# A change to a kernel

A Trainium2 kernel in raw Bass for eight cores. Each change is traced through the code before it is run; then its result is given, and at the end why.

## The inputs

From the reference program:

~~~python
kernel_name = 'mk_prb_d1_jaxref_r4_0fa56d'
~~~

The reference program's inputs, by name, type and shape, before any split over the cores:

~~~text
L0_attn_hidden_states: float32 [1, 2048, 512]
L0_attn_Wq: float32 [512, 512]
L0_attn_Wk: float32 [512, 512]
L0_attn_Wv: float32 [512, 512]
L0_attn_Wo: float32 [512, 512]
L0_attn_Wg1: float32 [16, 512]
L0_attn_Wg2: float32 [512, 16]
L0_attn_o_norm_weight: float32 [16]
L0_ffn_A: float32 [8, 64, 512]
L0_ffn_B: float32 [8, 512, 64]
L0_ffn_Wr: float32 [8, 512]
L0_ffn_br: float32 [8]
~~~

## The kernel

This version passes the check below. Parts that the changes do not touch are left out, as marked.

~~~python
from contextlib import ExitStack
import numpy as np
import concourse.bass as bass
from concourse import mybir
CORES = 8
P = 128
S = 2048
D = 512
NH = 32
HD = 16
HH = HD // 2
CH = 64
NCH = S // CH
# ... lines 14 to 16 left out
KT = D // P
ST = S // P
BW = 512
NB = S // BW
NQ = S // CORES
QT = NQ // P
VW = HD + 1
NPART = 3
SLOTS = 6
KR = SLOTS * HD
PART_ROWS = ((0, 3 * HD), (3 * HD, 5 * HD), (5 * HD, 6 * HD))
RING = 4
HB = 4
NHB = NH // HB
# ... lines 31 to 41 stand in the diff
AX = mybir.AxisListType
Q_AT = {"C": 0, "D": CH, "B": 2 * CH, "A": 3 * CH}
KEYS = {"A": (192, 512), "B": (128, 1024), "C": (64, 1536), "D": (0, 2048)}
RUN0 = [("B", i) for i in range(2)] + [("C", i) for i in range(3)]
RUN1 = [("A", 0)] + [("D", i) for i in range(4)]
NP_ = len(RUN0)
assert all(KEYS[q][1] == BW * sum(1 for r in RUN0 + RUN1 if r[0] == q) for q in "ABCD")
# ... lines 49 to 58 left out
GROUPS = [[[1, 2], [3, 4]], [[5, 0, 9], [6, 7, 10]], [[8, 11, 12, 13], [14, 15]]]
NG = len(GROUPS)
# ... lines 61 to 77 left out
TURN_BANK = 6
# ... lines 79 to 92 left out
def unit_width(u):
    return BW if UNITS[u][0] else NQ
# ... lines 95 to 97 left out
def merge_after(h):
    if h in (NH - HB, NH):
        return h // HB - 1
    if HB < h < NH - HB and h % HB == 2:
        return h // HB - 1
    return None
assert [merge_after(_h) for _h in range(NH + 1) if merge_after(_h) is not None] == list(range(NHB))
def gates_at(h):
    bt = (h + 7) // HB
    return bt if (h + 7) % HB == 0 and 2 <= bt < NHB else None
S1_USES = []
for _h in range(NH):
    for _n in range(NP_):
        if _n == 2 and _h >= 2 and gates_at(_h - 2) is not None:
            S1_USES.append(("gates", gates_at(_h - 2)))
        S1_USES.append((_h, _n))
def s1_at(h, n):
    return S1_USES.index((h, n))
MISC_USES = [("low rank", 0), ("km turned", 0), ("km ordered", 0), ("logits", 0), ("km turned", 1), ("km ordered", 1), ("gates", 0), ("gates", 1), ("masks", 0),
             ("max", 0)]
for _h in range(NH + 1):
    if 1 <= _h + 1 < NH:
        MISC_USES.append(("max", _h + 1))
    if merge_after(_h) is not None:
# ... lines 122 to 124 left out
def masks_at(h):
    return misc_at("masks", 0) if h < HB else misc_at("max", h - 2)
def rows_of(h):
    return (h, h + 2) if h and HB <= h + 2 < NH else (h,)
def build(nc, x, xt, xq, wqkv, wlr, wg2, wo, wa, wb, onorm, br, rope, ropeq, krows, cbias, fut, perm, identf, identb, tri,
          own, pick, sel, means, out):
    q_parts = nc.dram_tensor("q_parts", (NPART, NH, HD, NQ), BF16, kind="Internal").ap()
    k_parts = nc.dram_tensor("k_parts", (NPART, NH, HD, S), BF16, kind="Internal").ap()
    m_parts = nc.dram_tensor("m_parts", (NH, HD, NPART, NCH), BF16, kind="Internal").ap()
# ... lines 134 to 136 left out
    with ExitStack() as ctx:
        def sb(name, shape, dt):
            return ctx.enter_context(nc.sbuf_tensor(name, shape, dt))
        def sem(name):
            return ctx.enter_context(nc.semaphore(name))
        ps = ctx.enter_context(nc.psum_tensor("ps", [P, 8, BW], F32))
# ... lines 143 to 145 left out
        def carve(stage, words):
            at = place[stage]
            place[stage] = at + words
            assert place[stage] <= ARENA, (stage, place)
            return arena[:, at:at + words]
        xh = sb("xh", [P, 2, KT, BW], F32R)
        xl = sb("xl", [P, 2, KT, BW], F32R)
        wh = sb("wh", [P, 2, KT, D], F32R)
        wl = sb("wl", [P, 2, KT, D], F32R)
        xnq = sb("xnq", [P, KT, NQ], F32)
        idf = sb("idf", [P, P], F32)
# ... lines 157 to 162 left out
        lr = sb("lr", [P, NQ], F32)
# ... lines 164 to 166 left out
        qstack = sb("qstack", [P, NH, NQ], BF16)
        mstack = sb("mstack", [P, NH, NCH], BF16)
        maskq = sb("maskq", [P, NH, QT, NCH], BF16)
        raw = vall[:, 0:2 * KT * D].rearrange("p (w k n) -> p w k n", w=2, k=KT)
        tokens = qstack[:].rearrange("p h c -> p (h c)").bitcast(F32).rearrange("p (s t d) -> p s t d", s=2, d=D)
        x_sb, xt_sb = tokens[:, 0], tokens[:, 1]
        early = vall[:, 2 * KT * D:4 * KT * D].rearrange("p (s t d) -> p s t d", s=2, d=D)
# ... lines 174 to 178 left out
        wq_sb = carve("A", KT * D).rearrange("p (k n) -> p k n", k=KT)
# ... lines 180 to 183 left out
        csq = carve("A", 2 * NQ).rearrange("p (k c) -> p k c", k=2)
# ... lines 185 to 196 left out
        wg2_sb = carve("A", D)
# ... lines 198 to 205 left out
        stage = carve("B", 2 * HB * NQ).rearrange("p (s c) -> p s c", s=2 * HB)
        sq_first = carve("B", KT * NQ)
        hw = sq_first.rearrange("p (t n) -> p t n", t=QT)
        assert place["B"] == KT * D + 4 * 2 * BW
        sig = carve("B", KT * NQ).rearrange("p (k c) -> p k c", k=KT)
        merged = carve("B", 2 * NQ).rearrange("p (s c) -> p s c", s=2)
        GW = NCH + TOPK
        gate = carve("B", HB * QT * GW).rearrange("p (h t c) -> p h t c", h=HB, t=QT)
        ghit = carve("B", HB * QT * GW).rearrange("p (h t c) -> p h t c", h=HB, t=QT)
        top8 = carve("B", HB * QT * 8).rearrange("p (h t c) -> p h t c", h=HB, t=QT)
# ... lines 216 to 218 left out
        means_sb = carve("B", 2 * 32).rearrange("p (s k) -> p s k", s=2)
        onorm_sb = carve("B", 2)
        scratch = carve("B", 1)
        norm = carve("B", QT * NH).rearrange("p (t n) -> p t n", t=QT)
        wo_sb = carve("B", KT * D).rearrange("p (k n) -> p k n", k=KT)
        xres = carve("B", QT * D).rearrange("p (t d) -> p t d", t=QT)
        u_sb = carve("B", KT * NQ).rearrange("p (k c) -> p k c", k=KT)
        assert place["B"] >= 8704 + 2 * NPART * BW
        wb_sb = carve("B", KT * D).rearrange("p (k n) -> p k n", k=KT)
        esum = carve("B", QT * D).rearrange("p (t d) -> p t d", t=QT)
        hm = stage[:, 0:KT, :]
# ... lines 230 to 237 stand in the diff
        woh, wol = wh[:, 1], wl[:, 1]
        zh, zl = xh[:, 1, :, 0:NQ], xl[:, 1, :, 0:NQ]
        ld_x = [sem(f"ld_x{i}") for i in range(NB)]
        ld_xt = [sem(f"ld_xt_{i}") for i in range(2)]
        ld_xt0 = [sem(f"ld_xt0_{i}") for i in range(KT)]
        mean_set = sem("mean_set")
        w_mean = sem("w_mean")
# ... lines 245 to 297 left out
        s1_read = sem("s1_read")
# ... lines 299 to 301 left out
        exp_done = sem("exp_done")
# ... lines 303 to 311 left out
        hm_done = sem("hm_done")
        g_done = sem("g_done")
        sig_done = sem("sig_done")
        e_done = sem("e_done")
        e_read = sem("e_read")
        res_ready = sem("res_ready")
        sq_done = sem("sq_done")
# ... lines 319 to 331 stand in the diff
        wo_high = sem("wo_high")
        wo_split = sem("wo_split")
        o_done = sem("o_done")
        o_read = sem("o_read")
        st_o = sem("st_o")
        def pbank(u, half):
            return ps[:, 2 + (2 * u + half) % 4, 0:unit_width(u)]
        S1 = [ps[:, b, :] for b in range(2)]
        def s2_pair(i):
            b = 2 + 2 * (i % 2)
            return ps[:, b:b + 2, :].rearrange("p b c -> p (b c)")
        PV = ps[:, 6, 0:NQ]
        MISC = ps[:, 7, :]
        MISCB = MISC.bitcast(BF16)
        block = ctx.enter_context(nc.Block())
        def lowest(ops, eng, v):
# ... lines 348 to 350 left out
            ops.tensor_tensor(parts[:, v % 4, :, 2, 0:wd], rot[:, v % 4, :, 0:wd], parts[:, v % 4, :, 1, 0:wd],
                              ALU.subtract).then_inc(lo_done, 1)
        def residual(ops, eng, v):
# ... lines 354 to 358 left out
            ops.tensor_tensor(rot[:, v % 4, :, 0:wd], rot[:, v % 4, :, 0:wd], parts[:, v % 4, :, 0, 0:wd],
                              ALU.subtract).then_inc(res_done, 1)
        def masked(ops, eng, bt):
            eng.wait_ge(tk_step, 3 * bt + 3)
            mq = maskq[:, HB * bt:HB * bt + HB, :, :]
            ops.tensor_scalar(mq, ghit[:, :, :, 0:NCH], HIT, MASK, ALU.is_lt, ALU.mult).then_inc(mk_step, 1)
            eng.wait_ge(mk_step, bt + 1)
            ops.tensor_tensor(mq, mq, fut_sb[:].unsqueeze(1).broadcast_to((P, HB, QT, NCH)), ALU.add).then_inc(mask_ready, 1)
        @block.sync
        def _(sp):
# ... lines 369 to 382 left out
            sp.dma_start(idf[:], identf).then_inc(ld_id, 16)
# ... lines 384 to 390 left out
            sp.dma_start(wg2_sb[0:HD, :], wg2).then_inc(ld_gate, 16)
# ... lines 392 to 401 left out
            def load_parts(dst, src, done):
                for a, (r0, r1) in enumerate(PART_ROWS):
                    n = (r1 - r0) // HD
                    sp.dma_start(dst[r0:r1], src[a].unsqueeze(1).broadcast_to((HD, n) + tuple(src.shape[2:]))).then_inc(done, 16)
# ... lines 406 to 430 left out
            def load_means(g):
                sp.wait_ge(st_km[g], 16)
                for a, (r0, r1) in enumerate(PART_ROWS):
                    n = (r1 - r0) // HD
# ... lines 435 to 437 left out
            def load_queries(g):
                for s, n in slot_uses(0, g):
                    sp.wait_ge(st_part[s], 32 * n)
                for r0, r1 in PART_ROWS:
                    n = (r1 - r0) // HD
# ... lines 443 to 454 left out
            sp.dma_start(kstack[KR:P, :, :], krows.unsqueeze(1).broadcast_to((NCH, RING, S))).then_inc(ld_rows, 16)
# ... lines 456 to 474 left out
            sp.dma_start(xres, xqr).then_inc(ld_res, 16)
            for dst, src in ((sel_sb, sel), (means_sb, means), (onorm_sb, onorm), (wo_sb, wo)):
                sp.dma_start(dst, src).then_inc(ld_b, 16)
            for h in range(NH - RING):
                sp.wait_ge(s2_done, NG * (h + 1))
                load_stack(h + RING)
            for t in range(QT):
                sp.wait_ge(o_read, t + 1)
                sp.dma_start(outr[:, t, :], osb[:, t, :]).then_inc(st_o, 16)
            sp.wait_ge(st_o, 16 * QT)
        @block.tensor
        def _(pe):
# ... lines 487 to 549 left out
            def v_tile(t):
                n, at = t // 4, t % 4 * P
# ... lines 552 to 575 left out
            def gate_products(dst, bt):
                for r in range(HB):
                    for t in range(QT):
                        h, at = HB * bt + r, (QT * r + t) * NCH
# ... lines 580 to 582 left out
            def first_gates(bt):
                misc_free("gates", bt)
                pe.wait_ge(ld_m[0], 96)
                gate_products(MISC, bt).then_inc(misc_done, 1)
            def gates(bt):
                i = s1_at("gates", bt)
                wait(pe, s1_read, i - 1)
# ... lines 590 to 593 left out
            def first_masks():
                pe.wait_ge(mask_ready, 1)
                misc_free("masks", 0)
                for h in range(HB):
                    for t in range(QT):
                        at = (QT * h + t) * P
                        mm = pe.transpose(MISCB[KR:P, at:at + P], maskq[:, h, t, :], idb[:], tile_position=(0, KR))
                mm.then_inc(misc_done, 1)
            def max_rows(h):
                heads = rows_of(h)
                pe.wait_ge(mask_ready, heads[-1] // HB + 1)
                pe.wait_ge(mx_ready, h + 1)
                misc_free("max", h)
                for n, i in enumerate(heads):
                    for t in range(QT):
                        at = (QT * n + t) * P
                        mm = pe.transpose(MISCB[KR:P, at:at + P], maskq[:, i, t, :], idb[:], tile_position=(0, KR))
                mm.then_inc(misc_done, 1)
            def merge(bt):
                pe.wait_ge(pv_read, HB * (bt + 1))
# ... lines 614 to 618 left out
            def piece(h, n):
                i = s1_at(h, n)
                wait(pe, s1_read, i - 1)
# ... lines 622 to 626 left out
                for quad in range(4):
                    q, r = (RUN0, RUN1)[quad // 2][n]
                    at, o = 32 * quad, S1[i % 2][32 * quad:32 * quad + 32, :]
# ... lines 630 to 632 left out
                for quad in range(4):
                    at, o = 32 * quad, S1[i % 2][32 * quad:32 * quad + 32, :]
# ... lines 635 to 637 left out
            def scores(h, g):
                i = NG * h + g
                wait(pe, exp_done, i - 1)
# ... lines 641 to 652 left out
            def values(h, g):
                i = NG * h + g
                pe.wait_ge(exp_done, i + 1)
# ... lines 656 to 662 left out
            def turn_means(g):
                pe.wait_ge(ks_done, key_sums_before(UNITS.index((1, g, NB - 1)) + 1))
                misc_free("km turned", g)
                for i in range(2 * g, 2 * g + 2):
                    mm = pe.transpose(MISC[0:NCH, i * P:(i + 1) * P], ksum[:, i, :], idf[:])
                mm.then_inc(misc_done, 1)
            def order_means(g):
                misc_free("km ordered", g)
                for i in range(2 * g, 2 * g + 2):
                    mm = pe.matmul(MISC[:, i * NCH:(i + 1) * NCH], kmT[0:NCH, i * P:(i + 1) * P], perm_sb[0:NCH, :],
# ... lines 673 to 677 left out
            def gate_factor():
                pe.wait_ge(proj_read, NU)
                pe.wait_ge(ld_gate, 32)
                for j in range(KT):
                    pe.matmul(ps[:, 2 + j // 2, (j % 2) * NQ:(j % 2 + 1) * NQ], wg2_sb[0:HD, j * P:(j + 1) * P], lr[0:HD, :],
# ... lines 683 to 728 left out
            def expert(t):
# ... lines 730 to 732 left out
                for k in range(KT):
                    if t == 0:
                        pe.wait_ge(wa_split, k + 1)
                    for a, b in ((xnh, wah), (xnh, wal), (xnl, wah)):
                        mm = pe.matmul(ps[:, 2 + t, :], a[:, k, t * P:(t + 1) * P], b[:, k, :],
                                       start=(k == 0 and a is xnh and b is wah), stop=(k == KT - 1 and a is xnl))
                mm.then_inc(h_done, 1)
            def turn_hidden(t):
                pe.wait_ge(hw_done, t + 1)
                for j in range(KT):
                    mm = pe.transpose(ps[:, 4 + t, j * P:(j + 1) * P], hw[:, t, j * P:(j + 1) * P], idf[:])
                mm.then_inc(ht_done, 1)
            def expert_output(t, k):
# ... lines 746 to 748 left out
                mm = pe.matmul(ps[:, 4 + t, :], hm[:, k, t * P:(t + 1) * P], wb_sb[:, k, :], start=(k == 0), stop=(k == KT - 1))
# ... lines 750 to 766 left out
            expert_output(0, 3)
            max_rows(0)
            piece(1, 1)
            expert_output(1, 0)
            piece(1, 2)
            expert_output(1, 1)
            piece(1, 3)
# ... lines 774 to 810 stand in the diff
                if h + 2 < NH:
                    piece(h + 2, 0)
                if h >= 1:
                    values(h - 1, 1)
                if h + 2 < NH:
# ... lines 816 to 821 stand in the diff
                    scores(h, 1)
                    scores(h, 2)
                if h + 2 < NH:
                    piece(h + 2, 2)
                if h + 1 < NH:
# ... lines 827 to 837 stand in the diff
                    piece(h + 2, 4)
                if merge_after(h) is not None:
# ... lines 840 to 853 stand in the diff
                act.wait_ge(ln_step, 3 * n + 3)
                nc.scalar.activation(rstd[:, n, :], rstd[:, n, :], ACT.Sqrt).then_inc(ln_sqrt, 1)
            def token_high(b, k):
                if b == 0:
                    act.wait_ge(ld_xt0[k], 16)
                else:
                    act.wait_ge(ld_xt[b % 2], 16 * ((b + 1) // 2))
                if b > 1 and k == 0:
                    act.wait_ge(v_done, 4 * (b - 1))
                nc.scalar.copy(xh[:, b % 2, k, :], xt_of(b)[:, k, :]).then_inc(xh_done, 1)
            def weight_high(k):
                act.wait_ge(w_centred, k + 1)
                nc.scalar.copy(wh[:, 0, k, :], raw[:, 0, k, :]).then_inc(wh_done, 1)
            def query_rows():
                act.wait_ge(tp_done, 1)
                turned = ps[:, TURN_BANK:TURN_BANK + 2, :].rearrange("p b (k c) -> p (b k) c", c=NQ)
                nc.scalar.copy(xnq[:, :, 0:CH], turned[:, :, CH:2 * CH])
                nc.scalar.copy(xnq[:, :, CH:2 * CH], turned[:, :, 0:CH])
                nc.scalar.copy(xnq[:, :, 2 * CH:NQ], turned[:, :, 2 * CH:NQ]).then_inc(xnq_ready, 1)
            def v_copy(t):
# ... lines 874 to 878 left out
                nc.scalar.activation(v4[:, :, t, 0:HD], ps[:, V_BANKS[t % len(V_BANKS)], :].rearrange("p (h d) -> p h d", h=NH),
                                     ACT.Copy, scale=rstd[:, t // 4, t % 4:t % 4 + 1]).then_inc(v_read, 1)
            def high(u):
# ... lines 882 to 885 left out
                nc.scalar.copy(parts[:, u % 4, :, 0, 0:wd], rot[:, u % 4, :, 0:wd]).then_inc(hi_done, 1)
            def middle(u):
                wd = unit_width(u)
                act.wait_ge(res_done, u + 1)
                nc.scalar.copy(parts[:, u % 4, :, 1, 0:wd], rot[:, u % 4, :, 0:wd]).then_inc(mid_done, 1)
            act.wait_ge(mean_set, 1)
            nc.scalar.activation(mv[:, 0, 0:1], mean_sb[:, 0:1], ACT.Sqrt).then_inc(sqrt_loaded, 1)
# ... lines 893 to 896 left out
            for i in range(2):
                act.wait_ge(w_centred, KT + i + 1)
                nc.scalar.copy(wh[:, 1, 2 * i:2 * i + 2, :].rearrange("p k n -> p (k n)"),
# ... lines 900 to 932 left out
            nc.scalar.copy(lr[0:24, :], MISC[0:24, 0:NQ]).then_inc(misc_read, 1)
            def turned_means(g):
                act.wait_ge(misc_done, misc_at("km turned", g) + 1)
                nc.scalar.copy(kmT[0:NCH, 2 * g * P:(2 * g + 2) * P], MISC[0:NCH, 2 * g * P:(2 * g + 2) * P]).then_inc(misc_read, 1)
# ... lines 937 to 948 left out
            nc.scalar.copy(xnh, xnq[:]).then_inc(xn_high, 1)
            v_copy(10)
            v_copy(11)
            nc.scalar.copy(wah, wa_sb).then_inc(wa_high, 1)
            act.wait_ge(rt_step, 3)
            nc.scalar.activation(lexp, lexp, ACT.Exp).then_inc(rt_exp, 1)
            for i in range(2):
                act.wait_ge(g_done, 2 * i + 2)
                nc.scalar.activation(sig[:, 2 * i:2 * i + 2, :].rearrange("p k c -> p (k c)"), ps[:, 2 + i, :],
# ... lines 958 to 960 left out
            def first_mask_rows():
                act.wait_ge(misc_done, misc_at("masks", 0) + 1)
                nc.scalar.copy(qstack[KR:P, 0:HB, :].rearrange("p h c -> p (h c)"), MISCB[KR:P, :]).then_inc(misc_read, 1)
            def max_rows(h):
                act.wait_ge(misc_done, misc_at("max", h) + 1)
                heads = rows_of(h)
                nc.scalar.copy(qstack[KR:P, h:heads[-1] + 1:2, :],
                               MISCB[KR:P, 0:NQ * len(heads)].rearrange("p (h c) -> p h c", c=NQ)).then_inc(misc_read, 1)
            def hidden(i):
                act.wait_ge(ht_done, i + 1)
                nc.scalar.copy(hm[:, :, i * P:(i + 1) * P], ps[:, 4 + i, :].rearrange("p (k c) -> p k c", k=KT)).then_inc(hm_done, 1)
            def expert_sums(t):
                act.wait_ge(e_done, t + 1)
                nc.scalar.copy(esum[:, t, :], ps[:, 4 + t, :]).then_inc(e_read, 1)
            first_mask_rows()
            act.wait_ge(b_init, 1)
            nc.scalar.activation(scratch, idf[:, 0:1], ACT.Exp)
# ... lines 978 to 982 left out
            def exponential(h, g):
                i = NG * h + g
                act.wait_ge(s2_done, i + 1)
                wait(act, pv_done, i - PROBS + 1)
                nc.scalar.activation(prob[:, i % PROBS, 0:WIDTH[g]], s2_pair(i)[:, 0:WIDTH[g]], ACT.Exp,
                                     scale=float(HD) ** -0.5).then_inc(exp_done, 1)
            def evacuate(h):
                act.wait_ge(pv_done, NG * (h + 1))
                if h >= 2 * HB:
                    act.wait_ge(misc_done, misc_at("merge", h // HB - 2) + 1)
                nc.scalar.copy(stage[:, h % (2 * HB), :], PV).then_inc(pv_read, 1)
# ... lines 994 to 1007 stand in the diff
                if h and merge_after(h - 1) is not None:
                    merged_rows(merge_after(h - 1))
# ... lines 1010 to 1016 stand in the diff
                    max_rows(h + 1)
# ... lines 1018 to 1033 stand in the diff
                dve.wait_ge(w_mean, 1)
                nc.vector.tensor_tensor(raw[:, 0, k, :], raw[:, 0, k, :], ps[:, W_MEAN[0], :], ALU.subtract).then_inc(w_centred, 1)
            def centre_pair(i):
                dve.wait_ge(w_mean, 2)
                nc.vector.tensor_tensor(raw[:, 1, 2 * i:2 * i + 2, :], raw[:, 1, 2 * i:2 * i + 2, :],
                                        ps[:, W_MEAN[1], :].unsqueeze(1).broadcast_to((P, 2, D)), ALU.subtract).then_inc(w_centred, 1)
            def statistics(n):
                dve.wait_ge(ld_x[n], 16)
                for t in range(4):
                    cp = nc.vector.bn_stats(stats[:, t, :], x_of(n)[:, t, :])
                cp.then_inc(ln_step, 1)
                dve.wait_ge(ln_step, 3 * n + 1)
                for t in range(4):
                    cp = nc.vector.bn_aggr(mv[:, t, :], stats[:, t, :])
                cp.then_inc(ln_step, 1)
                dve.wait_ge(ln_step, 3 * n + 2)
                nc.vector.tensor_scalar(rstd[:, n, :], mv[:, :, 1], LN_EPS, None, ALU.add).then_inc(ln_step, 1)
            def inverse_deviations(n):
                dve.wait_ge(ln_sqrt, n + 1)
                nc.vector.reciprocal(rstd[:, n, :], rstd[:, n, :]).then_inc(ln_inv, 1)
            def normalise_queries():
                dve.wait_ge(ln_inv, 1)
                for t in range(QT):
                    cp = nc.vector.tensor_scalar(x_sb[:, t, :], x_sb[:, t, :], mv[:, t, 0:1], rstd[:, 0, t:t + 1],
                                                 ALU.subtract, ALU.mult)
                cp.then_inc(xq_ready, 1)
            def fold(n):
                dve.wait_ge(ld_rope[n % 2], 16 * (n // 2 + 1))
                dve.wait_ge(spread_done, n + 1)
                nc.vector.tensor_tensor(cs[:, n % 2], cs[:, n % 2], ps[:, ROW_BANK, :].unsqueeze(1).broadcast_to((P, 2, BW)),
                                        ALU.mult).then_inc(folded, 1)
            def route():
# ... lines 1066 to 1069 left out
                nc.vector.tensor_tensor(
                    lg[:, :, 0:NE], MISC[:, 0:48].rearrange("p (t r) -> p t r", t=QT)[:, :, 16:16 + NE],
                    br_sb.unsqueeze(1).broadcast_to((P, QT, NE)), ALU.add).then_inc(misc_read, 1)
# ... lines 1073 to 1075 left out
                for t in range(QT):
                    cp = nc.vector.match_replace(lghit[:, t, :], lmax8[:, t, :], lg[:, t, :], HIT)
                cp.then_inc(rt_step, 1)
                nc.vector.tensor_tensor(lexp, lg[:, :, 0:NE], lmax8[:, :, 0:1].broadcast_to((P, QT, NE)),
                                        ALU.subtract).then_inc(rt_step, 1)
            def route_weight():
                dve.wait_ge(rt_exp, 1)
                nc.vector.tensor_reduce(lsum, lexp, AX.X, ALU.add).then_inc(rt_step, 1)
                dve.wait_ge(rt_step, 4)
                nc.vector.tensor_scalar(lsum, lsum, float(RANK), None, ALU.mult).then_inc(rt_step, 1)
                dve.wait_ge(rt_step, 5)
                nc.vector.reciprocal(lsum, lsum).then_inc(rt_step, 1)
                dve.wait_ge(rt_step, 6)
                nc.vector.scalar_tensor_tensor(out=ew[:], in0=lghit[:, :, 0:NE], scalar=HIT,
                                               in1=lsum.unsqueeze(2).broadcast_to((P, QT, NE)),
                                               op0=ALU.is_equal, op1=ALU.mult).then_inc(rt_step, 1)
            def weight_low(k):
                dve.wait_ge(wh_done, k + 1)
                nc.vector.tensor_tensor(wl[:, 0, k, :], raw[:, 0, k, :], wh[:, 0, k, :].bitcast(F32), ALU.subtract).then_inc(wl_done, 1)
            def token_low(b, k):
                n = KT * b + k
                dve.wait_ge(xh_done, n + 1)
                nc.vector.tensor_tensor(xl[:, b % 2, k, :], xt_of(b)[:, k, :], xh[:, b % 2, k, :].bitcast(F32),
                                        ALU.subtract).then_inc(x_split, 1)
            def rotate(u):
# ... lines 1101 to 1112 left out
                nc.vector.tensor_tensor(pr[:, 0], lo, cos, ALU.mult)
                nc.vector.tensor_tensor(pr[:, 1], hi, sin, ALU.mult)
                nc.vector.tensor_tensor(pr[:, 2], lo, sin, ALU.mult)
                nc.vector.tensor_tensor(pr[:, 3], hi, cos, ALU.mult).then_inc(proj_read, 1)
            def key_sums(v):
                w, g, n = UNITS[v]
                dve.wait_ge(rot_done, v + 1)
                nc.vector.tensor_reduce(ksum[:, 2 * g:2 * g + 2, 8 * n:8 * n + 8],
                                        rot[:, v % 4].rearrange("p a (c k) -> p a c k", k=CH), AX.X,
                                        ALU.add).then_inc(ks_done, 1)
            nc.vector.memset(mean_sb, 1.0 / D).then_inc(mean_set, 1)
# ... lines 1124 to 1166 left out
            def split_means(g):
                at = misc_at("km ordered", g)
                dve.wait_ge(misc_done, at + 1)
                here = slice(2 * g, 2 * g + 2)
                sums = MISC[:, 2 * g * NCH:(2 * g + 2) * NCH].rearrange("p (i c) -> p i c", i=2)
                nc.vector.tensor_scalar(kmp[:, here, 0, :], sums, 1.0 / CH, None, ALU.mult).then_inc(km_step, 1)
                dve.wait_ge(km_step, 4 * g + 1)
                nc.vector.scalar_tensor_tensor(out=kmean[:, here, :], in0=sums, scalar=1.0 / CH, in1=kmp[:, here, 0, :],
                                               op0=ALU.mult, op1=ALU.subtract).then_inc(km_step, 1)
                nc.vector.scalar_tensor_tensor(out=kmp[:, here, 1, :], in0=sums, scalar=1.0 / CH, in1=kmp[:, here, 0, :],
                                               op0=ALU.mult, op1=ALU.subtract).then_inc(misc_read, 1)
                dve.wait_ge(km_step, 4 * g + 2)
                dve.wait_ge(misc_read, at + 1)
                nc.vector.tensor_tensor(kmp[:, here, 2, :], kmean[:, here, :], kmp[:, here, 1, :], ALU.subtract).then_inc(km_step, 2)
# ... lines 1181 to 1189 left out
            nc.vector.tensor_tensor(xnl, xnq[:], xnh.bitcast(F32), ALU.subtract).then_inc(xn_split, 1)
            nc.vector.memset(gate[:, :, :, NCH:GW], SENT)
            dve.wait_ge(ld_const, 16 * 6)
            def biased(bt):
                if bt < 2:
                    i, done, read, src = misc_at("gates", bt), misc_done, misc_read, MISC
                else:
                    i, done, read = s1_at("gates", bt), s1_done, s1_read
# ... lines 1198 to 1200 left out
                nc.vector.tensor_tensor(gate[:, :, :, 0:NCH], src[:, 0:HB * QT * NCH].rearrange("p (h t c) -> p h t c", h=HB, t=QT),
                                        cbias_sb[:].unsqueeze(1).broadcast_to((P, HB, QT, NCH)), ALU.add).then_inc(read, 1)
            def largest(bt, r):
                if r == 0 and bt < 2:
                    dve.wait_ge(misc_read, misc_at("gates", bt) + 1)
                elif r == 0:
                    dve.wait_ge(s1_read, s1_at("gates", bt) + 1)
                for t in range(QT):
                    cp = nc.vector.max(top8[:, r, t, :], gate[:, r, t, 0:NCH])
                if r == HB - 1:
                    cp.then_inc(tk_step, 1)
            def chosen(bt, r):
# ... lines 1213 to 1217 left out
                for t in range(QT):
                    cp = nc.vector.match_replace(ghit[:, r, t, :], top8[:, r, t, :], gate[:, r, t, :], HIT)
                if r == HB - 1:
                    cp.then_inc(tk_step, 1)
            def piece(h, n):
                i = s1_at(h, n)
                dve.wait_ge(s1_done, i + 1)
                nc.vector.tensor_reduce(mxp[:, h % 2, n:n + 1], S1[i % 2], AX.X, ALU.max).then_inc(s1_read, 1)
            def maxima_own(h):
                dve.wait_ge(s1_read, s1_at(h, NP_ - 1) + 1)
                nc.vector.tensor_tensor(mxs, mxp[:, h % 2, :].unsqueeze(1).broadcast_to((P, QT, NP_)), pick_sb[:],
                                        ALU.add).then_inc(mx_step, 1)
# ... lines 1230 to 1233 left out
            def weigh(t):
                dve.wait_ge(h_done, t + 1)
                dve.wait_ge(rt_step, 7)
                nc.vector.tensor_tensor(hw[:, t, :].rearrange("p (e r) -> p e r", e=NE),
                                        ps[:, 2 + t, :].rearrange("p (e r) -> p e r", e=NE),
                                        ew[:, t, :].unsqueeze(2).broadcast_to((P, NE, RANK)), ALU.mult).then_inc(hw_done, 1)
            for bt in range(2):
                biased(bt)
                for r in range(HB):
                    largest(bt, r)
                for r in range(HB):
# ... lines 1245 to 1248 left out
            dve.sem_inc(b_init, 1)
            weigh(0)
            weigh(1)
            for n in range(NP_):
                piece(0, n)
            maxima_own(0)
            piece(1, 0)
# ... lines 1256 to 1273 stand in the diff
                nc.vector.tensor_copy(stage[:, h % (2 * HB), :], PV).then_inc(pv_read, 1)
            for h in range(NH + 1):
                if h + 2 < NH:
                    piece(h + 2, 0)
                if h + 1 < NH:
                    maxima_own(h + 1)
                if h + 2 < NH:
# ... lines 1281 to 1283 left out
                bt, step = (h + 7) // HB, (h + 7) % HB
                gating = 2 <= bt < NHB
                if gating and step == 0:
                    biased(bt)
                if gating:
                    for r in range(2 * (step % 2), 2 * (step % 2) + HB // 2):
                        if step < 2:
                            largest(bt, r)
                        else:
                            chosen(bt, r)
                for n in range(2, NP_):
                    if h + 2 < NH:
                        piece(h + 2, n)
# ... lines 1297 to 1322 stand in the diff
                pool.wait_ge(wh_done, KT + i + 1)
                nc.gpsimd.tensor_tensor(wl[:, 1, 2 * i:2 * i + 2, :].rearrange("p k n -> p (k n)"),
                                        raw[:, 1, 2 * i:2 * i + 2, :].rearrange("p k n -> p (k n)"),
                                        wh[:, 1, 2 * i:2 * i + 2, :].rearrange("p k n -> p (k n)").bitcast(F32),
                                        ALU.subtract).then_inc(wlv_done, 1)
            pool.wait_ge(wlv_done, 2)
            pool.wait_ge(wl_done, KT)
            pool.wait_ge(x_split, 2 * KT)
            pool.wait_ge(ln_step, 3 + 1)
            nc.gpsimd.memset(v4[:, :, :, HD:VW], 1.0).then_inc(ones_set, 1)
            def rotation_sums(u):
# ... lines 1334 to 1337 left out
                nc.gpsimd.tensor_tensor(rot[:, u % 4, 0, 0:wd], pr[:, 0], pr[:, 1], ALU.subtract)
                nc.gpsimd.tensor_tensor(rot[:, u % 4, 1, 0:wd], pr[:, 2], pr[:, 3], ALU.add).then_inc(rot_done, 1)
# ... lines 1340 to 1364 left out
            for k in range(KT):
                nc.gpsimd.tensor_tensor(wal[:, k, :], wa_sb[:, k, :], wah[:, k, :].bitcast(F32), ALU.subtract).then_inc(wa_split, 1)
# ... lines 1367 to 1370 left out
            nc.gpsimd.tensor_tensor(xres, xres, esum, ALU.add).then_inc(res_ready, 1)
            def gated(bt):
# ... lines 1373 to 1377 left out
                nc.gpsimd.tensor_tensor(merged[:, e, :], merged[:, e, :], onorm_sb[:, e:e + 1].broadcast_to((P, NQ)),
                                        ALU.mult).then_inc(u_step, 1)
                pool.wait_ge(u_step, bt + j + 1)
                if e == 0:
                    nc.gpsimd.tensor_tensor(u_sb[:, j, :], merged[:, e, :], sig[:, j, :], ALU.mult).then_inc(u_done, 1)
                else:
                    nc.gpsimd.tensor_tensor(merged[:, e, :], merged[:, e, :], sig[:, j, :], ALU.mult).then_inc(u_step, 1)
                    pool.wait_ge(u_step, bt + j + 2)
                    nc.gpsimd.tensor_tensor(u_sb[:, j, :], u_sb[:, j, :], merged[:, e, :], ALU.add).then_inc(u_done, 1)
            for bt in range(2, NHB):
                masked(nc.gpsimd, pool, bt)
                if bt >= 3:
                    gated(bt - 3)
                if bt == 2:
                    pool.wait_ge(ld_b, 16 * 4)
                    pool.wait_ge(v_done, ST)
# ... lines 1394 to 1401 stand in the diff
    import concourse.bacc as bacc
    from concourse.bass_utils import run_bass_kernel_spmd
    bf = ml_dtypes.bfloat16
    def tiled(w):
        return np.ascontiguousarray(w.reshape(KT, P, -1).transpose(1, 0, 2))
    x = np.asarray(L0_attn_hidden_states).reshape(NCH, CH, D)
    halves = np.arange(D).reshape(2, 16, 2, HH).transpose(0, 2, 1, 3).reshape(-1)
# ... lines 1409 to 1411 left out
    inv = (np.float32(1.0) / np.float32(10000.0) ** (np.arange(0, HD, 2, dtype=np.float32) / np.float32(HD))).astype(np.float32)
    after = np.arange(CH)[None, :] > np.arange(CH)[:, None]
    tri = np.tile(np.where(after, MASK, 0.0), (2, 1)).astype(bf)
    full, none, late = np.full((CH, CH), MASK), np.zeros((CH, CH)), np.where(after.T, MASK, 0.0)
    own = np.stack([np.block([[full, late], [late, none]]),
                    np.block([[late, full], [none, late]])], axis=1).astype(bf)
# ... lines 1418 to 1426 left out
    for e in range(2):
        for r in range(4):
            sel[32 * r:32 * r + HD, e, HD * e:HD * e + HD] = np.eye(HD)
            sel[32 * r + HD, e, HD - HD * e:2 * HD - HD * e] = 1.0
            means[32 * r + HD * e:32 * r + HD * e + HD, e, 2 * r + e] = 1.0 / HD
            means[32 * r + HD - HD * e, e, 2 * r + e] = RMS_EPS
            onorm[32 * r + HD * e:32 * r + HD * e + HD, e] = np.asarray(L0_attn_o_norm_weight).reshape(HD)
    rows = np.arange(D).reshape(KT, 2, HB, HD).transpose(0, 2, 1, 3).reshape(-1)
    shared = {
        "wqkv": wqkv, "wlr": wlr, "wg2": np.ascontiguousarray(np.asarray(L0_attn_Wg2).T[:, rows]),
        "wo": tiled(np.asarray(L0_attn_Wo).T[rows]), "wa": tiled(np.asarray(L0_ffn_A).reshape(NE * RANK, D).T),
        "wb": tiled(np.asarray(L0_ffn_B).transpose(0, 2, 1).reshape(NE * RANK, D)),
# ... lines 1439 to 1447 left out
    for c in range(CORES):
# ... lines 1449 to 1458 left out
        maps.append({
            "x": np.ascontiguousarray(x[keys].reshape(S, D)), "xt": tiled(x[keys].reshape(S, D).T), "xq": np.ascontiguousarray(x[mine].reshape(NQ, D)),
# ... lines 1461 to 1468 left out
    out = nc.dram_tensor("out", (NQ, D), F32, kind="ExternalOutput").ap()
    build(nc, *args, out)
    r = run_bass_kernel_spmd(nc, maps, core_ids=list(range(CORES)))
    y = np.empty((NCH, CH, D), np.float32)
    for c in range(CORES):
        y[queries[c]] = r.results[c]["out"].reshape(QT * 2, CH, D)
    return y.reshape(1, S, D)
~~~

## The check

Each version is built for the chip and then run in the instruction-level simulator with its race detector on. The run must end, and the outputs must be finite and agree with the reference within bounds. A version can fail by a data race, a semaphore race, a deadlock, NaN or inf, wrong values, a read of memory that it has not written, or a refusal by the build. The simulator fills memory that was never written with NaN and refuses most reads of bytes that still belong to an earlier tile.

## Change 1, to the kernel above

~~~diff
--- before.py
+++ after.py
@@ -31,11 +31,13 @@
 NEG = -1e30
 MASK = -float(2 ** 46)
 SENT = 3.0e38
+RSQRT_GUESS = 0x5f3759df
 HIT = 2.0e38
 RMS_EPS = 1e-6
 LN_EPS = 1e-5
 F32 = mybir.dt.float32
 BF16 = mybir.dt.bfloat16
+I32 = mybir.dt.int32
 F32R = mybir.dt.float32r
 ALU = mybir.AluOpType
 ACT = mybir.ActivationFunctionType
@@ -230,8 +232,7 @@
         late = qstack[:].rearrange("p h c -> p (h c)").bitcast(F32)
         sq_at = [sq_first[:, NQ * i:NQ * (i + 1)] for i in range(NHB // 2)] + [late[:, NQ * i:NQ * (i + 1)] for i in range(NHB // 2)]
         z = late[:, KT * NQ:2 * KT * NQ].rearrange("p (k c) -> p k c", k=KT)
-        wide = late[:, 3 * KT * NQ:3 * KT * NQ + QT * D].rearrange("p (t n) -> p t n", t=QT)
-        ms_sb = late[:, 2 * KT * NQ:2 * KT * NQ + NQ]
+        newton = late[:, 3 * KT * NQ:3 * KT * NQ + 3 * QT * NH].rearrange("p (s t n) -> p s t n", s=3, t=QT)
         osb = late[:, 2 * KT * NQ:2 * KT * NQ + QT * D].rearrange("p (t d) -> p t d", t=QT)
         wah, wal = xh[:, 0], xl[:, 0]
         xnh, xnl = wh[:, 0, :, 0:NQ], wl[:, 0, :, 0:NQ]
@@ -319,13 +320,14 @@
         u_step = sem("u_step")
         u_done = sem("u_done")
         ms_done = sem("ms_done")
-        ms_read = sem("ms_read")
-        ms_turned = sem("ms_turned")
-        sqrt_done = sem("sqrt_done")
+        root_done = sem("root_done")
+        root_step = sem("root_step")
         sqrt_loaded = sem("sqrt_loaded")
-        norm_step = sem("norm_step")
         norm_done = sem("norm_done")
         wide_done = sem("wide_done")
+        last_step = sem("last_step")
+        last_high = sem("last_high")
+        last_split = sem("last_split")
         z_done = sem("z_done")
         z_high = sem("z_high")
         z_split = sem("z_split")
@@ -774,37 +776,47 @@
             expert_output(1, 2)
             piece(1, 4)
             expert_output(1, 3)
-            def mean_squares(batches):
-                pe.wait_ge(sq_done, max(batches) + 1)
-                for bt in batches:
-                    r = 32 * (bt // 2)
-                    mm = pe.matmul(ps[r:r + 32, 1, 0:NQ], means_sb[:, bt % 2, :], sq_at[bt], start=(bt % 2 == 0),
-                                   stop=(bt % 2 == 1), tile_position=(0, r))
+            def wide_at(j):
+                b, at = ((0, 0), (0, NQ), (1, NQ), (3, 0))[j]
+                return ps[:, b, at:at + NQ]
+            def first_mean_squares():
+                pe.wait_ge(s1_read, len(S1_USES))
+                pe.wait_ge(sq_done, 2 * (KT - 1))
+                for t in range(QT):
+                    for j in range(KT - 1):
+                        for e in range(2):
+                            at = NH * t + 2 * HB * j
+                            mm = pe.matmul(ps[:, 1, at:at + 2 * HB], sq_at[2 * j + e][:, t * P:(t + 1) * P], means_sb[:, e, 0:2 * HB],
+                                           start=(e == 0), stop=(e == 1))
                 mm.then_inc(ms_done, 1)
-            def turn_squares(i):
-                pe.wait_ge(ms_read, i + 1)
-                rows = 32 * (KT - 1 + i)
+            def last_mean_squares():
+                pe.wait_ge(sq_done, NHB)
+                pe.wait_ge(exp_done, NG * NH - 1)
                 for t in range(QT):
-                    mm = pe.transpose(ps[:, i, NQ + t * P:NQ + t * P + rows], ms_sb[0:rows, t * P:(t + 1) * P],
-                                      idf[0:rows, 0:rows])
-                mm.then_inc(ms_turned, 1)
+                    for e in range(2):
+                        at = NH * t + 2 * HB * (KT - 1)
+                        mm = pe.matmul(ps[:, 2, at:at + 2 * HB], sq_at[NHB - 2 + e][:, t * P:(t + 1) * P], means_sb[:, e, 0:2 * HB],
+                                       start=(e == 0), stop=(e == 1))
+                mm.then_inc(ms_done, 1)
             def widen(j):
                 pe.wait_ge(norm_done, 1 if j < KT - 1 else 2)
-                if j == 2:
-                    pe.wait_ge(exp_done, NG * NH)
                 for t in range(QT):
-                    mm = pe.matmul(ps[:, 2 + j, t * P:(t + 1) * P],
-                                   wide[:, t, P * j:P * j + P], idf[:], start=True, stop=True)
+                    mm = pe.transpose(wide_at(j)[:, t * P:(t + 1) * P],
+                                      norm[:, t, 2 * HB * j:2 * HB * j + 2 * HB].unsqueeze(2).broadcast_to((P, 2 * HB, HD)), idf[:])
                 mm.then_inc(wide_done, 1)
-            def output(j):
-                pe.wait_ge(wo_split, 1)
-                pe.wait_ge(z_split, j + 1)
-                for t in range(QT):
-                    for a, b in ((zh, woh), (zh, wol), (zl, woh)):
-                        mm = pe.matmul(ps[:, 6 * t, :], a[:, j, t * P:(t + 1) * P], b[:, j, :], start=(j == 0 and a is zh and b is woh),
-                                       stop=(j == KT - 1 and a is zl))
-                    if j == KT - 1:
-                        mm.then_inc(o_done, 1)
+            def output(j, t):
+                if j == 0:
+                    pe.wait_ge(wo_split, 1)
+                    pe.wait_ge(z_done, KT - 1)
+                if j < KT - 1:
+                    pe.wait_ge(z_split, j + 1)
+                else:
+                    pe.wait_ge(last_split, 1)
+                for a, b in ((zh, woh), (zh, wol), (zl, woh)):
+                    mm = pe.matmul(ps[:, t, :], a[:, j, t * P:(t + 1) * P], b[:, j, :], start=(j == 0 and a is zh and b is woh),
+                                   stop=(j == KT - 1 and a is zl))
+                if j == KT - 1:
+                    mm.then_inc(o_done, 1)
             for h in range(NH + 1):
                 if h < NH:
                     scores(h, 0)
@@ -816,6 +828,10 @@
                     piece(h + 2, 1)
                 if h >= 1:
                     values(h - 1, 2)
+                if h == NH - 2:
+                    first_mean_squares()
+                if h == NH:
+                    output(0, 0)
                 if gates_at(h) is not None:
                     gates(gates_at(h))
                 if h < NH:
@@ -827,11 +843,9 @@
                     max_rows(h + 1)
                 if h + 2 < NH:
                     piece(h + 2, 3)
-                if h == NH - 2:
-                    pe.wait_ge(s1_read, len(S1_USES))
-                    mean_squares([0, 2, 4, 6, 1, 3, 5])
                 if h == NH - 1:
-                    turn_squares(0)
+                    for j in range(KT - 1):
+                        widen(j)
                 if h < NH:
                     values(h, 0)
                 if h + 2 < NH:
@@ -840,14 +854,14 @@
                     merge(merge_after(h))
                 if h == HB - 1:
                     pe.wait_ge(ld_b, 16 * 4)
-            mean_squares([NHB - 1])
-            for j in range(KT - 1):
-                widen(j)
-            turn_squares(1)
-            output(0)
+            output(0, 1)
+            last_mean_squares()
+            output(1, 0)
             widen(KT - 1)
-            for j in range(1, KT):
-                output(j)
+            output(1, 1)
+            for j in range(2, KT):
+                for t in range(QT):
+                    output(j, t)
         @block.scalar
         def _(act):
             def deviations(n):
@@ -994,14 +1008,15 @@
             def merged_rows(bt):
                 act.wait_ge(misc_done, misc_at("merge", bt) + 1)
                 nc.scalar.activation(sq_at[bt], MISC[:, 0:NQ], ACT.Square).then_inc(sq_done, 1)
+                if bt == NHB - 1:
+                    return
                 wait(act, u_done, bt - 1)
                 nc.scalar.copy(merged[:, bt % 2, :], MISC[:, 0:NQ]).then_inc(misc_read, 1)
-            def roots(i):
-                act.wait_ge(ms_turned, i + 1)
-                quarters = slice(0, KT - 1) if i == 0 else slice(KT - 1, KT)
-                turned = ps[:, i, NQ:2 * NQ].rearrange("p (t j n) -> p t j n", t=QT, n=32)
-                nc.scalar.activation(norm.rearrange("p t (j n) -> p t j n", j=KT)[:, :, quarters, :],
-                                     turned[:, :, quarters, 0:2 * HB], ACT.Sqrt).then_inc(sqrt_done, 1)
+            def last_roots():
+                act.wait_ge(ms_done, 2)
+                at = slice(2 * HB * (KT - 1), NH)
+                nc.scalar.activation(norm[:, :, at], ps[:, 2, 0:QT * NH].rearrange("p (t n) -> p t n", t=QT)[:, :, at],
+                                     ACT.Sqrt).then_inc(root_done, 1)
             for h in range(NH + 1):
                 if h < NH:
                     exponential(h, 0)
@@ -1010,7 +1025,7 @@
                 if 1 <= h < NH - 2:
                     evacuate(h - 1)
                 if h == NH:
-                    roots(0)
+                    nc.scalar.activation(scratch, idf[:, 0:1], ACT.Sqrt)
                 if h < NH:
                     exponential(h, 1)
                 if h + 1 < NH:
@@ -1018,16 +1033,9 @@
                 if h < NH:
                     exponential(h, 2)
             merged_rows(NHB - 1)
-            def output_high(j):
-                act.wait_ge(z_done, j + 1)
-                nc.scalar.copy(zh[:, j, :], z[:, j, :]).then_inc(z_high, 1)
-            act.wait_ge(ms_done, 2)
-            nc.scalar.copy(ms_sb[32 * (KT - 1):P, :], ps[32 * (KT - 1):P, 1, 0:NQ]).then_inc(ms_read, 1)
-            output_high(0)
-            roots(1)
-            output_high(1)
-            output_high(2)
-            output_high(3)
+            last_roots()
+            act.wait_ge(z_done, KT)
+            nc.scalar.copy(zh[:, KT - 1, :], z[:, KT - 1, :]).then_inc(last_high, 1)
         @block.vector
         def _(dve):
             def centre(k):
@@ -1256,18 +1264,43 @@
             maxima(0)
             for n in range(1, NP_):
                 piece(1, n)
-            def inverse(i):
-                dve.wait_ge(sqrt_done, i + 1)
-                at = slice(0, 8 * (KT - 1)) if i == 0 else slice(8 * (KT - 1), NH)
-                nc.vector.reciprocal(norm[:, :, at], norm[:, :, at]).then_inc(norm_step, 1)
-                dve.wait_ge(norm_step, i + 1)
-                n = at.stop - at.start
-                nc.vector.tensor_copy(wide[:, :, HD * at.start:HD * at.stop].rearrange("p t (n d) -> p t n d", d=HD),
-                                      norm[:, :, at].unsqueeze(3).broadcast_to((P, QT, n, HD))).then_inc(norm_done, 1)
+            def wide_at(j):
+                b, at = ((0, 0), (0, NQ), (1, NQ), (3, 0))[j]
+                return ps[:, b, at:at + NQ]
+            def inverse_roots():
+                here = slice(0, 2 * HB * (KT - 1))
+                x, minus_half, y = newton[:, 0, :, here], newton[:, 1, :, here], norm[:, :, here]
+                sq = newton[:, 2, :, here]
+                mean = ps[:, 1, 0:QT * NH].rearrange("p (t n) -> p t n", t=QT)[:, :, here]
+                dve.wait_ge(ms_done, 1)
+                nc.vector.tensor_copy(x, mean)
+                nc.vector.tensor_scalar(minus_half, mean, -0.5, None, ALU.mult).then_inc(root_step, 1)
+                dve.wait_ge(root_step, 1)
+                nc.vector.tensor_scalar(sq.bitcast(I32), x.bitcast(I32), 1, None, ALU.logical_shift_right).then_inc(root_step, 1)
+                dve.wait_ge(root_step, 2)
+                nc.vector.tensor_scalar(y.bitcast(I32), sq.bitcast(I32), -1, RSQRT_GUESS, ALU.mult, ALU.add).then_inc(root_step, 1)
+                for i in range(3):
+                    dve.wait_ge(root_step, 3 * i + 3)
+                    nc.vector.tensor_tensor(sq, y, y, ALU.mult).then_inc(root_step, 1)
+                    dve.wait_ge(root_step, 3 * i + 4)
+                    nc.vector.tensor_tensor(sq, sq, minus_half, ALU.mult).then_inc(root_step, 1)
+                    dve.wait_ge(root_step, 3 * i + 5)
+                    nc.vector.scalar_tensor_tensor(out=y, in0=sq, scalar=1.5, in1=y, op0=ALU.add,
+                                                   op1=ALU.mult).then_inc(root_step if i < 2 else norm_done, 1)
             def normed(j):
-                dve.wait_ge(wide_done, j + 1)
-                dve.wait_ge(u_done, 2 * j + 2)
-                nc.vector.tensor_tensor(z[:, j, :], ps[:, 2 + j, 0:NQ], u_sb[:, j, :], ALU.mult).then_inc(z_done, 1)
+                dve.wait_ge(wide_done, max(j + 1, 2))
+                if j < KT - 1:
+                    dve.wait_ge(u_done, 2 * j + 2)
+                else:
+                    dve.wait_ge(last_step, 2)
+                nc.vector.tensor_tensor(z[:, j, :], wide_at(j), u_sb[:, j, :], ALU.mult).then_inc(z_done, 1)
+            def gate_last():
+                dve.wait_ge(sq_done, NHB)
+                dve.wait_ge(u_done, NHB - 1)
+                nc.vector.scalar_tensor_tensor(out=merged[:, 1, :], in0=MISC[:, 0:NQ], scalar=onorm_sb[:, 1:2], in1=sig[:, KT - 1, :],
+                                               op0=ALU.mult, op1=ALU.mult).then_inc(last_step, 1)
+                dve.wait_ge(last_step, 1)
+                nc.vector.tensor_tensor(u_sb[:, KT - 1, :], u_sb[:, KT - 1, :], merged[:, 1, :], ALU.add).then_inc(last_step, 1)
             def evacuate(h):
                 dve.wait_ge(pv_done, NG * (h + 1))
                 dve.wait_ge(misc_done, misc_at("merge", h // HB - 2) + 1)
@@ -1297,26 +1330,21 @@
                 if NH - 2 <= h < NH:
                     evacuate(h - 1)
                 if h == NH - 2:
-                    dve.wait_ge(ms_done, 1)
-                    nc.vector.tensor_copy(ms_sb[0:32 * (KT - 1), :], ps[0:32 * (KT - 1), 1, 0:NQ]).then_inc(ms_read, 1)
+                    inverse_roots()
+                if h == NH - 1:
+                    for j in range(KT - 1):
+                        normed(j)
             evacuate(NH - 1)
-            def output_low(j):
-                dve.wait_ge(z_high, j + 1)
-                nc.vector.tensor_tensor(zl[:, j, :], z[:, j, :], zh[:, j, :].bitcast(F32), ALU.subtract).then_inc(z_split, 1)
-            inverse(0)
-            normed(0)
-            normed(1)
-            output_low(0)
-            inverse(1)
-            normed(2)
-            output_low(1)
-            normed(3)
-            output_low(2)
-            output_low(3)
+            gate_last()
+            dve.wait_ge(root_done, 1)
+            nc.vector.reciprocal(norm[:, :, 2 * HB * (KT - 1):NH], norm[:, :, 2 * HB * (KT - 1):NH]).then_inc(norm_done, 1)
+            normed(KT - 1)
+            dve.wait_ge(last_high, 1)
+            nc.vector.tensor_tensor(zl[:, KT - 1, :], z[:, KT - 1, :], zh[:, KT - 1, :].bitcast(F32), ALU.subtract).then_inc(last_split, 1)
             dve.wait_ge(res_ready, 1)
             for t in range(QT):
                 dve.wait_ge(o_done, t + 1)
-                nc.vector.tensor_tensor(osb[:, t, :], ps[:, 6 * t, :], xres[:, t, :], ALU.add).then_inc(o_read, 1)
+                nc.vector.tensor_tensor(osb[:, t, :], ps[:, t, :], xres[:, t, :], ALU.add).then_inc(o_read, 1)
         @block.gpsimd
         def _(pool):
             for i in range(2):
@@ -1394,8 +1422,15 @@
                     nc.gpsimd.tensor_copy(woh, wo_sb).then_inc(wo_high, 1)
                     pool.wait_ge(wo_high, 1)
                     nc.gpsimd.tensor_tensor(wol, wo_sb, woh.bitcast(F32), ALU.subtract).then_inc(wo_split, 1)
-            for bt in range(NHB - 3, NHB):
+            def split_quarter(j):
+                pool.wait_ge(z_done, j + 1)
+                nc.gpsimd.tensor_copy(zh[:, j, :], z[:, j, :]).then_inc(z_high, 1)
+                pool.wait_ge(z_high, j + 1)
+                nc.gpsimd.tensor_tensor(zl[:, j, :], z[:, j, :], zh[:, j, :].bitcast(F32), ALU.subtract).then_inc(z_split, 1)
+            for bt in range(NHB - 3, NHB - 1):
                 gated(bt)
+            for j in range(KT - 1):
+                split_quarter(j)
 def kernel(L0_attn_hidden_states, L0_attn_Wq, L0_attn_Wk, L0_attn_Wv, L0_attn_Wo, L0_attn_Wg1, L0_attn_Wg2,
            L0_attn_o_norm_weight, L0_ffn_A, L0_ffn_B, L0_ffn_Wr, L0_ffn_br):
     import ml_dtypes
~~~

### Trace

1. Inventory.
   - Constants: `RSQRT_GUESS` and `I32` are new.
   - Views: `wide` and `ms_sb` go. `newton` takes 192 words of `late` from word 3072.
   - Semaphores: `ms_read`, `ms_turned`, `sqrt_done` and `norm_step` go. `root_done`, `root_step`, `last_step`, `last_high` and `last_split` come.
   - PE: `first_mean_squares` (bank 1) at h=30, `widen(0..2)` (banks 0, 1) at h=31, `output(0,0)` (bank 0) at h=32. The tail uses banks 1, 2 and 3.
   - ACT: `merged_rows(7)` returns after Square, and `last_roots` reads bank 2.
   - DVE: `inverse_roots`, `normed` at h=31, `gate_last`, and the last `zl` quarter. The final add reads banks 0 and 1.
   - Pool: `gated` stops at batch 6, and `split_quarter(0..2)` follows.

2. Is `newton` free at h=30? `late` has 32·256/2 = 4096 words, 128 per head. Words 3072..3263 lie in heads 24 and 25. DVE writes after `dve.wait_ge(ms_done, 1)`, and PE raises that after `scores` of head 29. Matmuls complete in program order, so those heads have been read. `z` at 1024..2047 covers heads 8..15, `sq_at[4..7]` heads 0..7, and `osb` heads 16..23. Nothing overlaps.

3. First mean squares. PE waits `s1_read >= len(S1_USES)`. The last piece is (31,4), issued at h=29 and reduced by DVE at h=29, so the count is reachable and banks 0 and 1 are idle. `sq_done >= 6` needs batches 0..5. The merges fall after h=6,10,14,18,22,26,28,32, and ACT squares batch 5 at h=27, so this is reachable too. Output columns are 32t+8j, eight wide, for j=0..2, which gives 0..23 and 32..55. DVE reads `[:, :, 0:24]`, exactly those. Each pair starts and stops before the next pair. A later start clears bits of the bank but not data, as the Trainium skill's PSUM page states, so finished columns survive.

4. Is the layout right? With squares as the stationary operand, output partitions are queries. `means` has its value at column 2r+e, so eight columns suffice, and batch 2j+e fills norm columns 8j+2r+e. Broadcasting each by 16 and turning gives partition 16(2r+e)+d = 32r+16e+d. That is where `onorm[32 * r + HD * e ...]` puts the head. The values match.

5. Newton. `root_step` becomes 1 (minus_half), 2 (shift), 3 (guess). For i=0 the waits are 3,4,5 and the increments reach 6. For i=1 the waits are 6,7,8 and the increments reach 9. For i=2 the waits are 9,10,11 and the last instruction raises `norm_done` to 1. Every dependent read has its wait. The `x` copy carries no increment, but the instruction after it does, and the vector queue is strict FIFO. Only one input is PSUM in each reading instruction.

6. Is the integer guess damaged by fp32 arithmetic? The skill's vector pages say arithmetic is fp32, inexact above 2^24. The guess is near 1.6e9 and the halved bits near 5e8, so the error is about 100 units in the bit pattern, a relative error near 1e-5. The guess itself is about 3% off. Three steps give about 2e-3, 5e-6, then fp32 rounding. The shift is exact on raw bits. The mean includes an epsilon term, so it is positive. The encoding of immediates 1 and `RSQRT_GUESS` lies with the builder and is unseen.

7. Widening at h=31. PE waits `norm_done >= 1`, after which DVE has finished reading bank 1. `widen(0)` and `widen(1)` fill both halves of bank 0, and `widen(2)` fills bank 1 columns 256..511. DVE waits `max(j + 1, 2)`, so it reads bank 0 only when both writes there are over. `normed(2)` waits 3. No same-bank overlap remains.
   - The input to `transpose` is `(P, 8, 16)` with a step of 0 in the last dim, 128 elements in all, against a `(P, 128)` output. Dim 0 is still the partition and the later dims are element steps, so the pattern is encodable. fp32 in and fp32 out is legal. Whether the builder insists on two dims is not printed.

8. Cycle check, h=30 to 32. DVE `evacuate(29)` needs `pv_done` 90, from `values(29,2)`, which PE issues before `first_mean_squares`. `evacuate(30)` needs 93, issued before `widen`. `normed(0..2)` needs `u_done` 2, 4, 6, and Pool gives 6 after `gated(5)`. At h=32 PE issues `values(31,2)`, then `output(0,0)`, which waits `z_done` 3 and `z_split` 1. Pool reaches `split_quarter(0)` after `gated(6)`, whose merged rows ACT copied at h=29. `merge(7)` then waits `pv_read` 32 from `evacuate(31)`, which needs only `pv_done` 96. The chain terminates.

9. Output banks. `output(0,0)` overwrites bank 0 only after `z_done` 3, so `normed(0)` and `normed(1)` have read it. `output(0,1)` in bank 1 follows the same wait. The only start in each bank is at j=0 with `zh`, `woh`. Later work goes to banks 2 and 3, so the open groups keep their bits. `o_done` rises after `output(3,0)` and then `output(3,1)`, and DVE reads the matching bank.

10. Bank 2 and bank 3. i=94 is even and uses banks 2 and 3, while i=95 uses 4 and 5. `exp_done >= 95` covers i=94. `last_mean_squares` writes columns 24..31 and 56..63, and `last_roots` reads those after `ms_done` 2. `widen(3)` in bank 3 waits `norm_done` 2, from the reciprocal. ACT and DVE touch `norm[:, :, 24:32]` in turn through `root_done`.

11. Last batch gate. ACT squares from bank 7, and DVE waits `sq_done` 8 before reading bank 7, so the two do not meet. Without the `misc_read` increment no later MISC use starves, since merge 7 is the last entry. `u_done >= 7` covers Pool's write of `u_sb[:,3]` and its earlier read of `merged[:,1]`. `onorm_sb` and `sig` reach DVE through the same Pool chain, which waited for `ld_b` and itself used `sig`. The product onorm·sig·merged then the sum equals the removed `gated(7)`. `last_step` 1 and 2 order it before `normed(3)`.

12. Splits. Pool copies, waits `z_high` j+1, then subtracts, so the eight cores are ordered. The final quarter goes `z_done` 4, ACT `last_high`, DVE `last_split`, PE. `xh[:,1]` and `xl[:,1]` were free long before, being projection operands. The Sqrt preload at h=32 comes after the last Exp and writes only `scratch`. One semaphore more net is used; the total is not printed.

13. Weighing. No race, cycle or wrong layout follows from the printed lines. The riskiest new access is `output(0, 0)` over bank 0 still holding widened factors, and `pe.wait_ge(z_done, KT - 1)` closes it. What remains is builder acceptance of the three-dim broadcast transpose and of the int32 immediates. The forecast is a pass.

Verdict before the run: it passes the check (chance of passing: 77 in 100).

### Result

The version was refused by the build.

~~~text
AssertionError: matmul: the stationary operand (lhsT) lowers to [[15750, 128], [1, 8], [0, 16]], which must be a [K, M] pattern with exactly one free dimension (got 3 dims including the partition dim); slice or rearrange lhsT so its free dims merge (the compiler back end: "RHS AP can only have one free dimension")
  line 1505, in kernel: build(nc, *args, out)
  line 487, in build: @block.tensor
  line 848, in _: widen(j)
  line 804, in widen: mm = pe.transpose(wide_at(j)[:, t * P:(t + 1) * P],
~~~

## Trying a fix

The message rejects the first operand after the output of `pe.transpose` in `widen`: that operand is stationary, and `norm[...].unsqueeze(2).broadcast_to((P, 2 * HB, HD))` lowers to free dims `[1, 8], [0, 16]`. One step-and-count pair cannot name each of eight values sixteen times, so they cannot merge. Change 1 removed `wide`, where `tensor_copy` had written the repetitions as 128 adjacent words. Steps 7 and 13 left this acceptance open. This repair writes the repetitions before PE loads them, without meeting `newton` at words 3072..3263. Words 2048..3071 hold 2·512 words in heads 16..23, already consumed at h=30, and `osb` needs them only after the last widening. The copies must follow the Newton result and the last reciprocal and raise `norm_done`. No other printed stationary operand of the change repeats.

~~~diff
--- before.py
+++ after.py
@@ -234,4 +234,5 @@
         z = late[:, KT * NQ:2 * KT * NQ].rearrange("p (k c) -> p k c", k=KT)
         newton = late[:, 3 * KT * NQ:3 * KT * NQ + 3 * QT * NH].rearrange("p (s t n) -> p s t n", s=3, t=QT)
+        wide = late[:, 2 * KT * NQ:2 * KT * NQ + QT * D].rearrange("p (t n) -> p t n", t=QT)
         osb = late[:, 2 * KT * NQ:2 * KT * NQ + QT * D].rearrange("p (t d) -> p t d", t=QT)
         wah, wal = xh[:, 0], xl[:, 0]
@@ -802,6 +803,5 @@
                 pe.wait_ge(norm_done, 1 if j < KT - 1 else 2)
                 for t in range(QT):
-                    mm = pe.transpose(wide_at(j)[:, t * P:(t + 1) * P],
-                                      norm[:, t, 2 * HB * j:2 * HB * j + 2 * HB].unsqueeze(2).broadcast_to((P, 2 * HB, HD)), idf[:])
+                    mm = pe.transpose(wide_at(j)[:, t * P:(t + 1) * P], wide[:, t, P * j:P * j + P], idf[:])
                 mm.then_inc(wide_done, 1)
             def output(j, t):
@@ -1287,5 +1287,10 @@
                     dve.wait_ge(root_step, 3 * i + 5)
                     nc.vector.scalar_tensor_tensor(out=y, in0=sq, scalar=1.5, in1=y, op0=ALU.add,
-                                                   op1=ALU.mult).then_inc(root_step if i < 2 else norm_done, 1)
+                                                   op1=ALU.mult).then_inc(root_step, 1)
+                dve.wait_ge(root_step, 12)
+                spread(0, 2 * HB * (KT - 1))
+            def spread(a, b):
+                nc.vector.tensor_copy(wide[:, :, HD * a:HD * b].rearrange("p t (n d) -> p t n d", d=HD),
+                                      norm[:, :, a:b].unsqueeze(3).broadcast_to((P, QT, b - a, HD))).then_inc(norm_done, 1)
             def normed(j):
                 dve.wait_ge(wide_done, max(j + 1, 2))
@@ -1338,5 +1343,7 @@
             gate_last()
             dve.wait_ge(root_done, 1)
-            nc.vector.reciprocal(norm[:, :, 2 * HB * (KT - 1):NH], norm[:, :, 2 * HB * (KT - 1):NH]).then_inc(norm_done, 1)
+            nc.vector.reciprocal(norm[:, :, 2 * HB * (KT - 1):NH], norm[:, :, 2 * HB * (KT - 1):NH]).then_inc(root_step, 1)
+            dve.wait_ge(root_step, 13)
+            spread(2 * HB * (KT - 1), NH)
             normed(KT - 1)
             dve.wait_ge(last_high, 1)
~~~

Each stationary slice of `wide` has one free dim of 128 adjacent words. `root_step` reaches 12 after three Newton steps and 13 after the reciprocal, so both copies read finished values, and `norm_done` still reaches 1 and 2. `osb` is overwritten after `o_done`, behind every widening on PE. No memory or semaphore is added. The integer guess and its immediates may still hide a second refusal or wrong values, since the build stopped before the vector block. Chance of passing: 79 in 100.

The patched version passed the check.

The run confirms that the build accepts the new operand and that the shared words, the waits and the values hold in the simulator; the patched version was not run on a chip. The patch cures the fault for the check. It gives up feeding the repeated view straight from `norm`: DVE writes it out in two more copies, and the waits on 12 and 13 order those copies' reads. The forecast's worry over the integer guess did not come true. That heads 16..23 were already consumed at h=30 rests partly on left-out lines, since the bodies that read `qstack` in `scores` and `piece` are not printed. No hunk was tested alone.

## Why change 1 failed

The rule comes from the build's message: the stationary operand of a matmul, outside the DoubleRow modes, must lower to exactly one free dimension, and the data operand of `pe.transpose` is that operand. Two free dims merge only when the outer step equals the inner step times the inner count. Here that would need 1 to equal 0·16. Before the change `widen` loaded `wide[:, t, P * j:P * j + P]`, one run of 128 words.

On a chip. The build refuses this version, so no program exists and nothing reaches a chip.

The trace in hindsight. Step 7 reached the right operand, "The input to `transpose` is `(P, 8, 16)` with a step of 0 in the last dim", then judged it "encodable" from the general operand layout. It left open "Whether the builder insists on two dims", and the forecast still went to a pass. It assumed that the stationary side takes whatever other operands take. The removed lines were the clue: the earlier kernel spent a DVE `tensor_copy` into `wide` to hand PE a plain slice, and the PE stationary operands printed elsewhere all reduce to one free dim.

Step 12's "One semaphore more net is used" is right: four removed, five added. Step 1's 192 words also recount correctly, 3·2·32. Step 6's "about 3% off" for the guess and the later error figures were asserted, not worked out. Step 1 is wrong that the tail uses banks 1, 2 and 3: `output(1, 0)` and the later `output(j, 0)` also write bank 0. Step 8 is wrong that `evacuate(31)` needs only `pv_done` 96: it also waits for the `misc_done` of merge 5, which PE raises after h=26. Neither slip bears on the refusal. The refused version ran none of the new Newton code, the bank reuse or the waits. The patched version keeps the bank reuse and the Newton arithmetic, moves the first `norm_done` from the last Newton step to the copy after it, and passed. That also settled the int32 immediates, which steps 6 and 13 had left open, as far as the check goes.

To carry over. When a change removes a staging copy and feeds a broadcast or strided view straight to a matmul or transpose, write out the stationary operand's [step, count] pairs and check that they merge into one free dimension.
